# A change to a kernel

A Trainium2 kernel in Tile for eight cores. Each change is traced through the code before it is run; then its result is given, and at the end why.

## The inputs

From the reference program:

~~~python
kernel_name = 'mk_adj_ffn_d2_adj_r2_33fd1d'
~~~

The reference program's inputs, by name, type and shape, before any split over the cores:

~~~text
x: bfloat16 [128, 64, 128]
adj: bfloat16 [128, 64, 64]
L0_gnn_weight: bfloat16 [128, 128]
L0_gnn_bias: bfloat16 [128]
L0_ffn_ln1_w: bfloat16 [128]
L0_ffn_ln2_w: bfloat16 [128]
L0_ffn_wq: bfloat16 [128, 128]
L0_ffn_wk: bfloat16 [64, 128]
L0_ffn_wv: bfloat16 [64, 128]
L0_ffn_wo: bfloat16 [128, 128]
L0_ffn_router_w: bfloat16 [8, 128]
L0_ffn_w1: bfloat16 [8, 341, 128]
L0_ffn_w2: bfloat16 [8, 128, 341]
L0_ffn_w3: bfloat16 [8, 341, 128]
L1_gnn_weight: bfloat16 [128, 128]
L1_gnn_bias: bfloat16 [128]
L1_ffn_router_w1: bfloat16 [128, 64]
L1_ffn_router_b1: bfloat16 [64]
L1_ffn_router_w2: bfloat16 [64, 6]
L1_ffn_router_b2: bfloat16 [6]
L1_ffn_expert_w1: bfloat16 [6, 128, 128]
L1_ffn_expert_b1: bfloat16 [6, 128]
L1_ffn_expert_w2: bfloat16 [6, 128, 128]
L1_ffn_expert_b2: bfloat16 [6, 128]
L1_ffn_expert_w3: bfloat16 [6, 128, 128]
L1_ffn_expert_b3: bfloat16 [6, 128]
~~~

## The kernel

This version passes the check below.

~~~python
import numpy as np
import ml_dtypes
import concourse.bass as bass
import concourse.tile as tile
from concourse import mybir
from concourse.libnrt import PhysicalAddress, get_dma_mask_from_physical, logical_to_physical_core_id
FP32 = mybir.dt.float32
FP16 = mybir.dt.float16
BF16 = mybir.dt.bfloat16
ALU = mybir.AluOpType
ACT = mybir.ActivationFunctionType
AX = mybir.AxisListType
LATE = (0,)
NT = 8
def input_shard_spec():
    s = ("core_a", "core_b", "hbm")
    return {"x": (s, None, None), "adj": (s, None, None)}
def _tables():
    inv = 1.0 / 10000.0 ** (np.arange(0, 32, 2, dtype=np.float32) / 32)
    fr = np.outer(np.arange(64, dtype=np.float32), inv)
    emb = np.concatenate([fr, fr], -1)
    blk = np.concatenate([np.cos(emb).T, np.sin(emb).T], 0)
    cs = np.concatenate([blk, blk], 0).astype(np.float32)
    f32 = np.concatenate(
        [cs / np.sqrt(np.float32(32.0)), cs], 1
    ).astype(np.float32)
    t = np.arange(128) % 64
    c = np.arange(64)
    neg = np.float32(-1e30)
    m1 = np.where(c[None, :] > t[:, None], neg, 0.0)
    m2 = np.where(t[:, None] > c[None, :], neg, 0.0)
    b16 = np.concatenate([np.eye(128), m1, m2], 1).astype(ml_dtypes.bfloat16)
    dup = np.zeros((128, 128), np.float32)
    for k in range(128):
        for m in range(128):
            if k // 64 == m // 64 and k % 32 == m % 32:
                dup[k, m] = 1.0
    sel = np.zeros((128, 16, 128), np.float32)
    for i in range(16):
        sel[i, i, 0:64] = -1.0
        sel[32 + i, i, 64:128] = -1.0
    h16 = np.concatenate([np.eye(128), dup], 1).astype(np.float16)
    sel8 = np.zeros((64, 8, 128), np.float32)
    for i in range(8):
        sel8[i, i, :] = 1.0
    s16 = np.concatenate([sel[0:64].reshape(64, 2048), sel8.reshape(64, 1024)], 1).astype(np.float16)
    return f32, b16, h16, s16
def kernel(tc: tile.TileContext, ins: dict, outs: list) -> None:
    nc = tc.nc
    out = outs[0]
    ins = {k: v[tuple(slice(None) for _ in v.shape)] for k, v in ins.items()}
    out = out[:, :, :]
    f32_np, b16_np, h16_np, s16_np = _tables()
    f32_d = nc.inline_tensor(f32_np, name="tabf32")
    b16_d = nc.inline_tensor(b16_np, name="tabb16")
    h16_d = nc.inline_tensor(h16_np, name="tabh16")
    s16_d = nc.inline_tensor(s16_np, name="tabs16")
    from contextlib import ExitStack
    with ExitStack() as ctx:
        wp = ctx.enter_context(tc.sbuf_pool(name="wp", bufs=1))
        sp = ctx.enter_context(tc.sbuf_pool(name="sp", bufs=4))
        mp = ctx.enter_context(tc.sbuf_pool(name="mp", bufs=4))
        dp = ctx.enter_context(tc.tile_pool(name="dp", bufs=4, space=bass.MemoryType.DRAM))
        ps = ctx.enter_context(tc.psum_pool(name="ps", bufs=1))
        BUFS = {"m0": 2, "m1": 2, "f": 2, "y": 1, "yb": 1}
        def bank(shape, dt, name, tag):
            return ps.tile(shape, dt, name=name, tag=tag, bufs=BUFS[tag])
        x_sb = wp.tile([128, NT, 128], BF16, name="x_sb")
        xv = ins["x"].flatten_outer_dims().rearrange("(j p) c -> p j c", p=128)
        ab = wp.tile([128, NT, 128], BF16, name="ab")
        adj_v = ins["adj"].rearrange("(j b) n m -> b n j m", b=2)
        tb16 = wp.tile([128, 256], BF16, name="tb16")
        th16 = wp.tile([128, 256], FP16, name="th16")
        tf32 = wp.tile([128, 128], FP32, name="tf32")
        g0w = wp.tile([128, 128], BF16, name="g0w")
        bias0 = wp.tile([1, 128], BF16, name="bias0")
        lnw_b = wp.tile([128, 1], BF16, name="lnw_b")
        nc.sync.dma_start(out=x_sb[:, 0:2, :], in_=xv[:, 0:2, :])
        nc.scalar.dma_start(out=ab[0:64, :, 0:64], in_=adj_v[0])
        nc.sync.dma_start(out=ab[64:128, :, 64:128], in_=adj_v[1])
        nc.scalar.dma_start(out=tb16[:], in_=b16_d[:, :])
        nc.vector.memset(ab[0:64, :, 64:128], 0.0)
        nc.vector.memset(ab[64:128, :, 0:64], 0.0)
        nc.sync.dma_start(out=x_sb[:, 2:8, :], in_=xv[:, 2:8, :])
        nc.gpsimd.dma_start(out=g0w[:], in_=ins["L0_gnn_weight"][:, :])
        nc.gpsimd.dma_start(out=bias0[:], in_=ins["L0_gnn_bias"].unsqueeze(0))
        nc.scalar.dma_start(out=th16[:], in_=h16_d[:, :])
        nc.gpsimd.dma_start(out=lnw_b[:], in_=ins["L0_ffn_ln1_w"].unsqueeze(1))
        nc.scalar.dma_start(out=tf32[:], in_=f32_d[:, :])
        identb, mask1, mask2 = tb16[:, 0:128], tb16[:, 128:192], tb16[:, 192:256]
        identh, duph = th16[:, 0:128], th16[:, 128:256]
        csq, csk = tf32[:, 0:64], tf32[:, 64:128]
        wqT = wp.tile([128, 1, 128], BF16, name="wqT")
        wkT = wp.tile([128, 1, 64], BF16, name="wkT")
        wvT = wp.tile([128, 1, 64], BF16, name="wvT")
        woT = wp.tile([128, 1, 128], BF16, name="woT")
        nc.sync.dma_start_transpose(wqT[:], ins["L0_ffn_wq"][:, :])
        nc.sync.dma_start_transpose(wkT[:], ins["L0_ffn_wk"][:, :])
        nc.sync.dma_start_transpose(wvT[:], ins["L0_ffn_wv"][:, :])
        nc.sync.dma_start_transpose(woT[:], ins["L0_ffn_wo"][:, :])
        ts16 = wp.tile([64, 3072], FP16, name="ts16")
        nc.sync.dma_start(out=ts16[:], in_=s16_d[:, :])
        selh = ts16[:, 0:2048].rearrange("p (i m) -> p i m", i=16)
        sel8 = ts16[0:8, 2048:3072].rearrange("p (i m) -> p i m", i=8)
        ln2b = wp.tile([128, 128], BF16, name="ln2b")
        nc.gpsimd.dma_start(out=ln2b[:], in_=ins["L0_ffn_ln2_w"].partition_broadcast(128))
        rwT = wp.tile([128, 8], BF16, name="rwT")
        nc.gpsimd.dma_start(out=rwT[:], in_=ins["L0_ffn_router_w"].rearrange("e c -> c e"))
        w1T = wp.tile([128, 1, 2720], BF16, name="w1T")
        w3T = wp.tile([128, 1, 2720], BF16, name="w3T")
        w2T = wp.tile([128, 3, 1024], BF16, name="w2T")
        w1f = ins["L0_ffn_w1"].flatten_outer_dims()
        w3f = ins["L0_ffn_w3"].flatten_outer_dims()
        w2f = ins["L0_ffn_w2"].flatten_outer_dims()
        t1 = wp.tile([128, 1, 128], BF16, name="t1")
        t3 = wp.tile([128, 1, 128], BF16, name="t3")
        nc.sync.dma_start_transpose(w1T[:, :, 0:2720], w1f[0:2720, :])
        nc.sync.dma_start_transpose(w3T[:, :, 0:2720], w3f[0:2720, :])
        nc.sync.dma_start_transpose(w2T[:, 0:2, :], w2f[:, 0:256])
        nc.sync.dma_start_transpose(w2T[:, 2:3, :], w2f[:, 213:341])
        nc.sync.dma_start_transpose(t1[:], w1f[2600:2728, :])
        nc.sync.dma_start_transpose(t3[:], w3f[2600:2728, :])
        g1w = wp.tile([128, 128], BF16, name="g1w")
        nc.sync.dma_start(out=g1w[:], in_=ins["L1_gnn_weight"][:, :])
        bias1 = wp.tile([128, 128], BF16, name="bias1")
        nc.sync.dma_start(out=bias1[:], in_=ins["L1_gnn_bias"].partition_broadcast(128))
        r1w = wp.tile([128, 64], BF16, name="r1w")
        nc.sync.dma_start(out=r1w[:], in_=ins["L1_ffn_router_w1"][:, :])
        r2w = wp.tile([65, 8], BF16, name="r2w")
        nc.gpsimd.memset(r2w[0:64, 6:8], 0.0)
        nc.gpsimd.memset(r2w[64:65, 6:8], -1e30)
        nc.sync.dma_start(out=r2w[0:64, 0:6], in_=ins["L1_ffn_router_w2"][:, :])
        nc.sync.dma_start(out=r2w[64:65, 0:6], in_=ins["L1_ffn_router_b2"].unsqueeze(0))
        rb1_b = wp.tile([64, 1], BF16, name="rb1_b")
        nc.sync.dma_start(out=rb1_b[:], in_=ins["L1_ffn_router_b1"].unsqueeze(1))
        eb_b = wp.tile([128, 2, 6], BF16, name="eb_b")
        nc.sync.dma_start(out=eb_b[:, 0, :], in_=ins["L1_ffn_expert_b1"].rearrange("e h -> h e"))
        nc.sync.dma_start(out=eb_b[:, 1, :], in_=ins["L1_ffn_expert_b2"].rearrange("e h -> h e"))
        b3 = wp.tile([6, 128], BF16, name="b3")
        nc.sync.dma_start(out=b3[:], in_=ins["L1_ffn_expert_b3"][:, :])
        e1 = wp.tile([128, 6, 128], BF16, name="e1")
        e2 = wp.tile([128, 6, 128], BF16, name="e2")
        e3 = wp.tile([128, 6, 128], BF16, name="e3")
        nc.sync.dma_start(out=e1[:], in_=ins["L1_ffn_expert_w1"].rearrange("e d h -> d e h"))
        nc.sync.dma_start(out=e2[:], in_=ins["L1_ffn_expert_w2"].rearrange("e d h -> d e h"))
        nc.sync.dma_start(out=e3[:], in_=ins["L1_ffn_expert_w3"].rearrange("e d h -> d e h"))
        nhalf = wp.tile([128, 16], FP32, name="nhalf")
        nc.gpsimd.memset(nhalf[:], -0.5)
        ones1 = wp.tile([128, 128], BF16, name="ones1")
        nc.gpsimd.memset(ones1[:], 1.0)
        lnw = wp.tile([128, 1], FP32, name="lnw")
        nc.gpsimd.tensor_copy(lnw[:], lnw_b[:])
        wpj = wp.tile([128, 6, 2, 32], BF16, name="wpj")
        q_src = wqT[:, 0, :].rearrange("c (a b d) -> c a b d", a=2, b=2)
        q_dst = wpj[:, 0:4, :, :].rearrange("c (b a) r d -> c a b r d", a=2, b=2)
        k_src = wkT[:, 0, :].rearrange("c (k d) -> c k d", k=2)
        k_dst = wpj[:, 4:6, :, :]
        for a in range(2):
            nc.gpsimd.tensor_copy(q_dst[:, a, :, 0, :], q_src[:, a])
            nc.gpsimd.tensor_scalar(q_dst[:, a, :, 1, 0:16], q_src[:, a, :, 16:32], -1.0, None, ALU.mult)
            nc.gpsimd.tensor_copy(q_dst[:, a, :, 1, 16:32], q_src[:, a, :, 0:16])
        nc.gpsimd.tensor_copy(k_dst[:, :, 0, :], k_src)
        nc.gpsimd.tensor_scalar(k_dst[:, :, 1, 0:16], k_src[:, :, 16:32], -1.0, None, ALU.mult)
        nc.gpsimd.tensor_copy(k_dst[:, :, 1, 16:32], k_src[:, :, 0:16])
        adjT = wp.tile([128, NT, 128], BF16, name="adjT")
        for hf in range(4):
            pt = bank([128, 2, 128], BF16, "pt", ("m0", "m1", "f", "yb")[hf])
            for t in range(2):
                nc.tensor.transpose(pt[:, t, :], ab[:, hf * 2 + t, :], identb)
            nc.scalar.copy(adjT[:, hf * 2 : hf * 2 + 2, :], pt[:])
        def rsqrt(dst, var, eps, n, nm, mul=1.0):
            tmp = sp.tile([128, n], FP32, name="rst_" + nm)
            nc.vector.tensor_scalar(tmp[:], var, mul, eps, ALU.mult, ALU.add)
            nc.gpsimd.tensor_tensor(dst, tmp[:], nhalf[:, 0:n], ALU.pow)
        def stats(src_tiles, n, nm):
            mv = sp.tile([128, n, 2], FP32, name="mv_" + nm)
            st = sp.tile([128, n, 6], FP32, name="st_" + nm)
            for t in range(n):
                nc.vector.bn_stats(st[:, t, :], src_tiles[t])
                nc.vector.bn_aggr(mv[:, t, :], st[:, t, :])
            return mv
        def small(n, nm, k=8):
            return sp.tile([128, n, k], FP32, name=nm)
        def bc(ap, n, k=8):
            return ap.broadcast_to([128, n, k])
        def exp_from(pl, n, nm):
            m8 = small(n, "m8_" + nm)
            for t in range(n):
                nc.vector.max(m8[:, t, :], pl[:, t, :])
            l = small(n, "l_" + nm)
            nc.vector.tensor_tensor(l[:], pl[:], bc(m8[:, :, 0:1], n), ALU.subtract)
            th = small(n, "th_" + nm)
            nc.scalar.activation(th[:], l[:], ACT.Tanh, scale=0.5)
            msk = small(n, "msk_" + nm)
            nc.vector.tensor_tensor(msk[:], pl[:], bc(m8[:, :, 1:2], n), ALU.is_ge)
            e = small(n, "e_" + nm)
            nc.vector.tensor_scalar(e[:], th[:], -1.0, 1.0, ALU.mult, ALU.add)
            nc.vector.reciprocal(e[:], e[:])
            nc.vector.scalar_tensor_tensor(e[:], th[:], 1.0, e[:], ALU.add, ALU.mult)
            z = small(n, "z_" + nm, 1)
            nc.vector.tensor_reduce(z[:, :, 0], e[:], axis=AX.X, op=ALU.add)
            em = small(n, "em_" + nm)
            nc.vector.tensor_tensor(em[:], e[:], msk[:], ALU.mult)
            s = small(n, "s_" + nm, 1)
            nc.vector.tensor_reduce(s[:, :, 0], em[:], axis=AX.X, op=ALU.add)
            return l, msk, em, z, s
        late = {}
        x1 = wp.tile([128, NT, 128], FP32, name="x1")
        acc = wp.tile([128, NT, 128], FP32, name="acc")
        flT = wp.tile([128, NT * 128], FP16, name="flT")
        flS = wp.tile([128, 8, NT * 128], FP16, name="flS")
        def front(hf):
            n = 2
            j0 = hf * n
            A = B = ("m0", "m1", "f", "yb")[hf]
            xs = [x_sb[:, j0 + t, :] for t in range(n)]
            mv = stats(xs, n, "a")
            rs = sp.tile([128, n], FP32, name="rs_a")
            rsqrt(rs[:], mv[:, :, 1], 1e-5, n, "a")
            xn = sp.tile([128, n, 128], FP16, name="xn")
            for t in range(n):
                nc.vector.tensor_scalar(
                    xn[:, t, :], xs[t], mv[:, t, 0:1], rs[:, t : t + 1], ALU.subtract, ALU.mult
                )
            pa = bank([128, n * 128], FP32, "pa", A)
            for t in range(n):
                nc.tensor.matmul(
                    pa[:, t * 128 : (t + 1) * 128], lhsT=xn[:, t, :], rhs=adjT[:, j0 + t, :], start=True, stop=True
                )
            ax = sp.tile([128, n * 128], FP16, name="ax")
            nc.scalar.copy(ax[:], pa[:])
            p1 = bank([128, n, 128], FP32, "p1", A)
            nc.tensor.matmul(
                p1[:], lhsT=identb, rhs=x_sb[:, j0 : j0 + n, :], start=True, stop=False, skip_group_check=True
            )
            nc.tensor.matmul(
                p1[:], lhsT=ones1[0:1, :], rhs=bias0[:].unsqueeze(1).broadcast_to([1, n, 128]), start=False, stop=False,
                skip_group_check=True,
            )
            for t in range(n):
                nc.tensor.matmul(
                    p1[:, t, :], lhsT=ax[:, t * 128 : (t + 1) * 128], rhs=g0w[:], start=False, stop=True,
                    skip_group_check=True,
                )
            mv = stats([p1[:, t, :] for t in range(n)], n, "b")
            x1h = x1[:, j0 : j0 + n, :]
            nc.scalar.copy(x1h, p1[:])
            r2 = sp.tile([128, 2, n], FP32, name="r2")
            tmp = sp.tile([128, 2, n], FP32, name="r2t")
            nc.vector.tensor_scalar(tmp[:, 1, :], mv[:, :, 1], 1.0 + 1e-6, 1e-11, ALU.mult, ALU.add)
            nc.vector.tensor_scalar(tmp[:, 0, :], mv[:, :, 1], 1e-5, None, ALU.add)
            nc.gpsimd.tensor_tensor(r2[:, 1, :], tmp[:, 1, :], nhalf[:, 0:n], ALU.pow)
            nc.gpsimd.tensor_tensor(r2[:, 0, :], tmp[:, 0, :], nhalf[:, 0:n], ALU.pow)
            h = sp.tile([128, n, 128], FP16, name="h")
            y = sp.tile([128, n, 128], FP32, name="y")
            for t in range(n):
                nc.vector.tensor_scalar(
                    h[:, t, :], p1[:, t, :], mv[:, t, 0:1], r2[:, 1, t : t + 1], ALU.subtract, ALU.mult
                )
            for t in range(n):
                nc.gpsimd.tensor_scalar(
                    y[:, t, :], x1[:, j0 + t, :], mv[:, t, 0:1], r2[:, 0, t : t + 1], ALU.subtract, ALU.mult
                )
            ph = bank([128, n * 128], FP16, "ph", A)
            for t in range(n):
                nc.tensor.transpose(ph[:, t * 128 : (t + 1) * 128], h[:, t, :], identh)
            hT = sp.tile([128, n * 128], FP16, name="hT")
            nc.scalar.activation(hT[:], ph[:], ACT.Copy, scale=lnw[:])
            qk = []
            for i, (nm, tab) in enumerate((("kc", csk), ("qa", csq), ("qb", csq))):
                j = (4, 0, 2)[i]
                pq = bank([128, n * 2, 64], FP32, "pq_" + nm, (A, B, A)[i])
                nc.tensor.matmul(pq[:], lhsT=wpj[:, j : j + 2, :, :], rhs=hT[:], start=True, stop=True)
                o = sp.tile([128, n * 2, 64], FP16, name="r_" + nm)
                nc.vector.tensor_tensor(o[:], pq[:], tab.unsqueeze(1).broadcast_to([128, n * 2, 64]), ALU.mult)
                qk.append(o)
            kc, qa, qb = qk
            pkd = bank([128, n * 2, 64], FP32, "pkd", B)
            nc.tensor.matmul(pkd[:], lhsT=duph, rhs=kc[:], start=True, stop=True)
            kd = sp.tile([128, n * 2, 64], FP16, name="kd")
            nc.scalar.copy(kd[:], pkd[:])
            pv = bank([128, n, 64], FP32, "pv", A)
            for t in range(n):
                nc.tensor.matmul(
                    pv[:, t, :], lhsT=hT[:, t * 128 : (t + 1) * 128], rhs=wvT[:, 0, :], start=True, stop=True
                )
            v = sp.tile([128, n, 2, 33], FP16, name="v")
            nc.gpsimd.memset(v[:, :, :, 32:33], 1.0)
            nc.scalar.copy(v[:, :, :, 0:32], pv[:].rearrange("p t (k d) -> p t k d", k=2))
            qt = (qa, qb)
            mx = sp.tile([128, n, 4], FP16, name="mx")
            s1 = []
            for kv in range(2):
                p = bank([128, n, 2, 64], FP32, "s1_%d" % kv, (A, B)[kv])
                nc.tensor.matmul(
                    p[:], lhsT=identb, rhs=mask1.unsqueeze(1).broadcast_to([128, 2 * n, 64]), start=True, stop=False,
                    skip_group_check=True,
                )
                s1.append(p)
            for kv in range(2):
                for t in range(n):
                    for b in range(2):
                        for hh in range(2):
                            nc.tensor.matmul(
                                s1[kv][64 * b : 64 * b + 64, t, hh, :],
                                lhsT=qt[hh][64 * kv : 64 * kv + 64, 2 * t + b, :],
                                rhs=kd[64 * kv : 64 * kv + 64, 2 * t + b, :],
                                start=False,
                                stop=True,
                                skip_group_check=True,
                            )
            for kv in range(2):
                nc.vector.tensor_reduce(
                    mx[:, :, 2 * kv : 2 * kv + 2], s1[kv][:], axis=AX.X, op=ALU.max
                )
            pm = bank([128, 64], FP16, "pm", A)
            mxf = mx[:].rearrange("p a b -> p (a b)")
            for b in range(2):
                nc.tensor.transpose(
                    pm[32 * b : 32 * b + 4 * n, :], mxf[64 * b : 64 * b + 64, :], identh[64 * b : 64 * b + 64, 64 * b : 64 * b + 64]
                )
            mT = sp.tile([64, 64], FP16, name="mT")
            nc.gpsimd.memset(mT[:], 0.0)
            for b in range(2):
                nc.scalar.copy(mT[32 * b : 32 * b + 4 * n, :], pm[32 * b : 32 * b + 4 * n, :])
            s2 = []
            for kv in range(2):
                p = bank([128, n, 2, 64], FP32, "s2_%d" % kv, (A, B)[kv])
                nc.tensor.matmul(
                    p[:], lhsT=identb, rhs=mask2.unsqueeze(1).broadcast_to([128, 2 * n, 64]), start=True, stop=False,
                    skip_group_check=True,
                )
                s2.append(p)
            for kv in range(2):
                for t in range(n):
                    for b in range(2):
                        for hh in range(2):
                            nc.tensor.matmul(
                                s2[kv][64 * b : 64 * b + 64, t, hh, :],
                                lhsT=kd[64 * kv : 64 * kv + 64, 2 * t + b, :],
                                rhs=qt[hh][64 * kv : 64 * kv + 64, 2 * t + b, :],
                                start=False,
                                stop=False,
                                skip_group_check=True,
                            )
            for kv in range(2):
                for t in range(n):
                    for hh in range(2):
                        nc.tensor.matmul(
                            s2[kv][:, t, hh, :],
                            lhsT=selh[:, t * 4 + 2 * kv + hh, :],
                            rhs=mT[:],
                            start=False,
                            stop=True,
                            skip_group_check=True,
                        )
            pe = []
            for kv in range(2):
                e = sp.tile([128, n, 2, 64], FP16, name="pe_%d" % kv)
                nc.scalar.activation(e[:], s2[kv][:], ACT.Exp)
                pe.append(e)
            yn = sp.tile([128, n, 4, 32], FP16, name="yn")
            rc = sp.tile([128, n, 4, 1], FP32, name="rc")
            for tp in range(n // 2):
                py = bank([128, 2, 4, 33], FP32, "py_%d" % tp, (A, B)[tp % 2])
                tt = slice(2 * tp, 2 * tp + 2)
                for b in range(2):
                    for t in range(2):
                        for hd in range(4):
                            nc.tensor.matmul(
                                py[64 * b : 64 * b + 64, t, hd, :],
                                lhsT=pe[hd // 2][64 * b : 64 * b + 64, 2 * tp + t, hd % 2, :],
                                rhs=v[64 * b : 64 * b + 64, 2 * tp + t, hd // 2, :],
                                start=True,
                                stop=True,
                                skip_group_check=True,
                            )
                nc.vector.reciprocal(rc[:, tt], py[:, :, :, 32:33])
                nc.vector.tensor_tensor(
                    yn[:, tt], py[:, :, :, 0:32], rc[:, tt].broadcast_to([128, 2, 4, 32]), ALU.mult
                )
            pyt = bank([128, n, 128], FP16, "pyt", B)
            for t in range(n):
                nc.tensor.transpose(pyt[:, t, :], yn[:, t, :, :].rearrange("p h d -> p (h d)"), identh)
            yT = sp.tile([128, n, 128], FP16, name="yT")
            nc.scalar.copy(yT[:], pyt[:])
            po = bank([128, n, 128], FP32, "po", A)
            for t in range(n):
                nc.tensor.matmul(po[:, t, :], lhsT=yT[:, t, :], rhs=woT[:, 0, :], start=True, stop=True)
            x3 = sp.tile([128, n, 128], FP32, name="x3")
            nc.vector.tensor_tensor(x3[:], po[:], y[:], ALU.add)
            ssq = sp.tile([128, n], FP32, name="ssq")
            junk = sp.tile([128, 128], BF16, name="junk")
            for t in range(n):
                nc.scalar.activation(junk[:], x3[:, t, :], ACT.Square, accum_out=ssq[:, t : t + 1])
            rs3 = sp.tile([128, n], FP32, name="rs3")
            rsqrt(rs3[:], ssq[:], 1e-6, n, "s", mul=1.0 / 128)
            fl = sp.tile([128, n, 128], FP32, name="fl")
            for t in range(n):
                nc.vector.scalar_tensor_tensor(
                    fl[:, t, :], x3[:, t, :], rs3[:, t : t + 1], ln2b[:], ALU.mult, ALU.mult
                )
            hl = sp.tile([128, 2, n, 128], FP16, name="hl")
            nc.scalar.copy(hl[:, 0], fl[:])
            nc.vector.tensor_tensor(hl[:, 1], fl[:], hl[:, 0], ALU.subtract)
            pf = bank([128, 2, n * 128], FP16, "pf", A)
            for i in range(2):
                for t in range(n):
                    nc.tensor.transpose(pf[:, i, t * 128 : (t + 1) * 128], hl[:, i, t, :], identh)
            flTh = flT[:, j0 * 128 : (j0 + n) * 128]
            nc.scalar.copy(flTh, pf[:, 0])
            lo = sp.tile([128, n * 128], FP16, name="lo")
            nc.vector.tensor_copy(lo[:], pf[:, 1])
            pl = bank([128, n, 8], FP32, "pl", B)
            for t in range(n):
                tk = slice(t * 128, (t + 1) * 128)
                nc.tensor.matmul(pl[:, t, :], lhsT=flTh[:, tk], rhs=rwT[:], start=True, stop=False)
                nc.tensor.matmul(pl[:, t, :], lhsT=lo[:, tk], rhs=rwT[:], start=False, stop=True)
            late["f%d" % hf] = nc.gpsimd.tensor_tensor(acc[:, j0 : j0 + n, :], x1h, x3[:], ALU.add)
            l, msk, em, z, s = exp_from(pl, n, "a")
            nc.vector.scalar_tensor_tensor(s[:], z[:], 1e-9, s[:], ALU.mult, ALU.add)
            nc.vector.reciprocal(s[:], s[:])
            if hf in LATE:
                wl = sp.tile([128, n, 8], FP32, name="wl")
                nc.vector.tensor_tensor(wl[:], em[:], bc(s[:], n), ALU.mult)
                late["w%d" % hf] = wl
                return
            w8 = sp.tile([128, n, 8], FP16, name="w8")
            nc.vector.tensor_tensor(w8[:], em[:], bc(s[:], n), ALU.mult)
            if hf == 1:
                wT = rows(w8, n, A, "a")
                for e in range(0, 8, 2):
                    pb = bank([128, 2, n * 128], FP32, "pb_a", A)
                    for u in range(2):
                        nc.tensor.matmul(pb[:, u, :], lhsT=sel8[:, e + u, :], rhs=wT[:], start=True, stop=True)
                    nc.vector.tensor_tensor(
                        flS[:, e : e + 2, j0 * 128 : (j0 + n) * 128], pb[:],
                        flTh.unsqueeze(1).broadcast_to([128, 2, n * 128]), ALU.mult,
                    )
            else:
                wb = spread(w8, n, 8, A, "a")
                for e in range(8):
                    dst = flS[:, e, j0 * 128 : (j0 + n) * 128]
                    (nc.vector if e % 2 == 0 else nc.gpsimd).tensor_tensor(dst, flTh, wb[:, e, :], ALU.mult)
        def rows(w, n, tag, nm):
            pw = bank([8, n * 128], FP16, "pw_" + nm, tag)
            for t in range(n):
                nc.tensor.transpose(pw[:, t * 128 : (t + 1) * 128], w[:, t, :], identh)
            wT = sp.tile([8, n * 128], FP16, name="wT_" + nm)
            nc.scalar.copy(wT[:], pw[:])
            return wT
        def spread(w, n, k, tag, nm, wT=None):
            if wT is None:
                wT = rows(w, n, tag, nm)
            d = dp.tile([k, n * 128], FP16, name="d_" + nm)
            nc.sync.dma_start(out=d[:], in_=wT[0:k, :])
            wb = sp.tile([128, k, n * 128], FP16, name="wb_" + nm)
            for i in range(0, k, k // 2):
                nc.sync.dma_start(
                    out=wb[:, i : i + k // 2, :].rearrange("p k m -> p (k m)"),
                    in_=d[i : i + k // 2, :].rearrange("k m -> (k m)").partition_broadcast(128),
                )
            return wb
        OFF = (0, 128, 213)
        KR = (128, 85, 128)
        def hid(w, tail, e, k):
            if e == 7 and k == 2:
                return tail[:, 0, :]
            o = 341 * e + OFF[k]
            return w[:, 0, o : o + 128]
        ybank = {}
        def moe0(g):
            tok = slice(g * 256, (g + 1) * 256)
            scaled = g in LATE
            if scaled:
                y2 = bank([128, 2, 2, 128], FP32, "y2", "y")
            else:
                y = bank([128, 2, 128], FP32, "y", "y")
                ybank[g] = y
            for pr in range(12):
                h1 = bank([128, 2, 256], FP32, "h1", "m0")
                h3 = bank([128, 2, 256], FP32, "h3", "m1")
                for u in range(2):
                    e, k = divmod(pr * 2 + u, 3)
                    nc.tensor.matmul(h1[:, u, :], lhsT=hid(w1T, t1, e, k), rhs=flT[:, tok], start=True, stop=True)
                for u in range(2):
                    e, k = divmod(pr * 2 + u, 3)
                    nc.tensor.matmul(
                        h3[:, u, :], lhsT=hid(w3T, t3, e, k), rhs=flT[:, tok] if scaled else flS[:, e, tok],
                        start=True, stop=True,
                    )
                sl = mp.tile([128, 2, 256], BF16, name="sl")
                nc.scalar.activation(sl[:], h1[:], ACT.Silu)
                hq = mp.tile([128, 2, 256], BF16, name="hq")
                nc.vector.tensor_tensor(hq[:], h3[:], sl[:], ALU.mult)
                for u in range(2):
                    i = pr * 2 + u
                    e, k = divmod(i, 3)
                    for t in range(2):
                        nc.tensor.matmul(
                            y2[:, e % 2, t, :] if scaled else y[:, t, :],
                            lhsT=hq[0 : KR[k], u, t * 128 : (t + 1) * 128],
                            rhs=w2T[0 : KR[k], k, e * 128 : (e + 1) * 128],
                            start=(k == 0 if scaled else i == 0) and t == 0,
                            stop=k == 2 if scaled else i == 23,
                            skip_group_check=True,
                        )
                    if scaled and k == 2:
                        for t in range(2):
                            nc.vector.scalar_tensor_tensor(
                                acc[:, 2 * g + t, :], y2[:, e % 2, t, :], late["w%d" % g][:, t, e : e + 1],
                                acc[:, 2 * g + t, :], ALU.mult, ALU.add,
                            )
        ob = wp.tile([128, NT, 128], BF16, name="ob")
        def back(g):
            n = 2
            j0 = n * g
            last = g == 3
            flip = [0]
            def F():
                flip[0] ^= 1
                return ("m0", "m1")[flip[0]] if last else "f"
            xin = acc[:, j0 : j0 + n, :]
            if g not in LATE:
                nc.vector.tensor_tensor(xin, ybank[g][:], xin, ALU.add)
            mv = stats([acc[:, j0 + t, :] for t in range(n)], n, "c")
            rs = sp.tile([128, n], FP32, name="rs_c")
            rsqrt(rs[:], mv[:, :, 1], 1e-5, n, "c")
            nc.vector.tensor_tensor(rs[:], rs[:], dinv[:, j0 : j0 + n], ALU.mult)
            xn = sp.tile([128, n, 128], BF16, name="xn_c")
            for t in range(n):
                nc.vector.tensor_scalar(
                    xn[:, t, :], acc[:, j0 + t, :], mv[:, t, 0:1], rs[:, t : t + 1], ALU.subtract, ALU.mult
                )
            xb = sp.tile([128, n, 128], FP32, name="xb_c")
            late[g] = nc.gpsimd.tensor_tensor(xb[:], xin, bias1[:].unsqueeze(1).broadcast_to([128, n, 128]), ALU.add)
            pa = bank([128, n * 128], FP32, "pa_c", F())
            for t in range(n):
                nc.tensor.matmul(
                    pa[:, t * 128 : (t + 1) * 128], lhsT=xn[:, t, :], rhs=adjT[:, j0 + t, :], start=True, stop=True
                )
            ax = sp.tile([128, n * 128], BF16, name="ax_c")
            nc.scalar.copy(ax[:], pa[:])
            p1 = bank([128, n, 128], FP32, "p1_c", F())
            for t in range(n):
                nc.tensor.matmul(p1[:, t, :], lhsT=ax[:, t * 128 : (t + 1) * 128], rhs=g1w[:], start=True, stop=True)
            x5 = sp.tile([128, n, 128], FP32, name="x5")
            for t in range(n):
                nc.vector.scalar_tensor_tensor(
                    x5[:, t, :], p1[:, t, :], dinv[:, j0 + t : j0 + t + 1], xb[:, t, :], ALU.mult, ALU.add
                )
            mv = stats([x5[:, t, :] for t in range(n)], n, "d")
            rs = sp.tile([128, n], FP32, name="rs_d")
            rsqrt(rs[:], mv[:, :, 1], 1e-5, n, "d")
            xn = sp.tile([128, n, 128], FP16, name="xn_d")
            for t in range(n):
                nc.vector.tensor_scalar(
                    xn[:, t, :], x5[:, t, :], mv[:, t, 0:1], rs[:, t : t + 1], ALU.subtract, ALU.mult
                )
            px = bank([128, n * 128], FP16, "px", F())
            for t in range(n):
                nc.tensor.transpose(px[:, t * 128 : (t + 1) * 128], xn[:, t, :], identh)
            xT = sp.tile([128, n * 128], FP16, name="xT")
            nc.scalar.copy(xT[:], px[:])
            pr = bank([64, n * 128], FP32, "pr", F())
            nc.tensor.matmul(pr[:], lhsT=r1w[:], rhs=xT[:], start=True, stop=True)
            rh = sp.tile([65, n * 128], FP16, name="rh")
            nc.gpsimd.memset(rh[64:65, :], 1.0)
            nc.scalar.activation(rh[0:64, :], pr[:], ACT.Relu, bias=rb1[:])
            pl = bank([128, n, 8], FP32, "pl_c", F())
            for t in range(n):
                nc.tensor.matmul(pl[:, t, :], lhsT=rh[:, t * 128 : (t + 1) * 128], rhs=r2w[:], start=True, stop=True)
            l, msk, em, z, s = exp_from(pl, n, "c")
            nc.vector.reciprocal(z[:], z[:])
            nc.vector.scalar_tensor_tensor(s[:], s[:], 2.0, z[:], ALU.subtract, ALU.mult)
            th = small(n, "th2", 1)
            nc.scalar.activation(th[:], s[:], ACT.Tanh, scale=-0.5)
            nc.vector.tensor_scalar(s[:], th[:], -0.5, 0.5, ALU.mult, ALU.add)
            nc.vector.tensor_tensor(msk[:], msk[:], bc(s[:], n), ALU.mult)
            nc.vector.scalar_tensor_tensor(l[:], l[:], 0.0, bc(th[:], n), ALU.is_ge, ALU.mult)
            w6 = sp.tile([128, n, 8], FP16, name="w6")
            nc.vector.tensor_tensor(w6[:], msk[:], l[:], ALU.add)
            a2s = []
            for pr in range(3):
                q1 = bank([128, 2, n * 128], FP32, "q1", F())
                a1 = mp.tile([128, 2, n * 128], BF16, name="a1")
                a2 = mp.tile([128, 2, n * 128], BF16, name="a2")
                for u in range(2):
                    nc.tensor.matmul(q1[:, u, :], lhsT=e1[:, 2 * pr + u, :], rhs=xT[:], start=True, stop=True)
                for u in range(2):
                    e = 2 * pr + u
                    nc.scalar.activation(a1[:, u, :], q1[:, u, :], ACT.Relu, bias=eb[:, 0, e : e + 1])
                q2 = bank([128, 2, n * 128], FP32, "q2", F())
                for u in range(2):
                    nc.tensor.matmul(q2[:, u, :], lhsT=e2[:, 2 * pr + u, :], rhs=a1[:, u, :], start=True, stop=True)
                for u in range(2):
                    e = 2 * pr + u
                    nc.scalar.activation(a2[:, u, :], q2[:, u, :], ACT.Relu, bias=eb[:, 1, e : e + 1])
                a2s.append(a2)
            wT = rows(w6, n, F(), "c")
            if not last:
                wb = spread(None, n, 6, None, "c", wT)
            yb = bank([128, n, 128], FP32, "yb", "y" if last else "yb")
            for t in range(n):
                nc.tensor.matmul(
                    yb[:, t, :], lhsT=wT[0:6, t * 128 : (t + 1) * 128], rhs=b3[:], start=t == 0, stop=False,
                    skip_group_check=True,
                )
            for pr in range(3):
                a3 = mp.tile([128, 2, n * 128], BF16, name="a3")
                if last:
                    pb = bank([128, 2, n * 128], FP32, "pb", F())
                    for u in range(2):
                        nc.tensor.matmul(pb[:, u, :], lhsT=sel8[:, 2 * pr + u, :], rhs=wT[:], start=True, stop=True)
                    nc.vector.tensor_tensor(a3[:], pb[:], a2s[pr][:], ALU.mult)
                else:
                    (nc.vector if pr != 1 else nc.gpsimd).tensor_tensor(
                        a3[:], a2s[pr][:], wb[:, 2 * pr : 2 * pr + 2, :], ALU.mult
                    )
                for u in range(2):
                    e = 2 * pr + u
                    for t in range(n):
                        nc.tensor.matmul(
                            yb[:, t, :], lhsT=a3[:, u, t * 128 : (t + 1) * 128], rhs=e3[:, e, :], start=False,
                            stop=e == 5, skip_group_check=True,
                        )
            nc.vector.tensor_tensor(ob[:, j0 : j0 + n, :], yb[:], x5[:], ALU.add)
        for hf in range(4):
            with nc.named_scope("F%d" % hf):
                front(hf)
        def behind(inst, key):
            tc.add_manual_dep(
                inst.ins, late[key].ins.name,
                mybir.DependencyInfo(mybir.DependencyClass.NoSync, mybir.DependencyReason.DATA),
                reason="issue order",
            )
        rb1 = wp.tile([64, 1], FP32, name="rb1")
        behind(nc.gpsimd.tensor_copy(rb1[:], rb1_b[:]), "f3")
        eb = wp.tile([128, 2, 6], FP32, name="eb")
        behind(nc.gpsimd.tensor_copy(eb[:], eb_b[:]), "f3")
        dsum = bank([128, NT], FP32, "dsum", "y")
        for t in range(NT):
            nc.tensor.matmul(dsum[:, t : t + 1], lhsT=adjT[:, t, :], rhs=ones1[:, 0:1], start=True, stop=True)
        dinv = wp.tile([128, NT], FP32, name="dinv")
        nc.vector.tensor_scalar(dinv[:], dsum[:], 1e-5, None, ALU.add)
        behind(nc.gpsimd.tensor_tensor(dinv[:], dinv[:], nhalf[:, 0:NT], ALU.pow), "f3")
        cuts = ((0, 4), (4, 6), (6, 8))
        every = [wp.tile([128, 8, b - a, 128], BF16, name="every%d" % i) for i, (a, b) in enumerate(cuts)]
        flat = [e[:].rearrange("p r j c -> p r (j c)") for e in every]
        ov = out.flatten_outer_dims().rearrange("(r j p) c -> p r j c", r=8, p=128)
        def mine(i):
            a, b = cuts[i]
            return ob[:, a:b, :].rearrange("p j c -> p (j c)")
        def store(i, j, eng):
            eng.dma_start(out=ov[:, :, cuts[i][0] + j, :], in_=every[i][:, :, j, :])
        def scoped(nm, fn, g):
            with nc.named_scope("%s%d" % (nm, g)):
                fn(g)
        scoped("M", moe0, 0)
        scoped("B", back, 0)
        scoped("M", moe0, 1)
        scoped("B", back, 1)
        scoped("M", moe0, 2)
        groups = [list(range(8))]
        tc.hold_ready_signals(groups, behind=late[1].ins)
        with tc.collective(replica_groups=groups, shared_outs=[e[:] for e in every], sems=3) as cc:
            def share(i):
                inc = cc.remote_dma_broadcast_einops(
                    flat[i], mine(i), remote_sem=cc.sems[i], repeat="R p f -> S p R f"
                )
                cc.wait_inc(cc.sems[i], inc, acquire=[every[i][:]])
            share(0)
            for j in range(4):
                store(0, j, nc.sync)
            scoped("B", back, 2)
            scoped("M", moe0, 3)
            scoped("B", back, 3)
            def send(i, engines, stores):
                for arm in tc.SwitchCoreId(engines):
                    rank = arm.logical % 8
                    root = logical_to_physical_core_id(arm.logical - rank, arm.node_id_4)
                    to = PhysicalAddress.from_phys(root, node_id=arm.node_id_4)
                    mask = get_dma_mask_from_physical(arm.pa.phys, root)
                    cc.remote_dma(
                        flat[i][:, rank, :], mine(i), remote_sem=cc.sems[i],
                        pid=to.pnc, routing_id=to.rid, dma_engine_mask=mask,
                    )
                    if rank == 0:
                        n = 0
                        for r in range(8):
                            src = logical_to_physical_core_id(arm.logical + r, arm.node_id_4)
                            n += get_dma_mask_from_physical(src, root).bit_count()
                        cc.wait_inc(cc.sems[i], n, acquire=[every[i][:]])
                        for j, eng in enumerate(stores):
                            store(i, j, eng)
            send(1, [mybir.EngineType.Pool, mybir.EngineType.SP], (nc.sync, nc.sync))
            send(2, [mybir.EngineType.Pool, mybir.EngineType.SP, mybir.EngineType.Activation], (nc.sync, nc.scalar))
~~~

## The check

Each version is built for the chip and then run in the instruction-level simulator with its race detector on. The run must end, and the outputs must be finite and agree with the reference within bounds. A version can fail by a data race, a semaphore race, a deadlock, NaN or inf, wrong values, a read of memory that it has not written, or a refusal by the build. The simulator fills memory that was never written with NaN and refuses most reads of bytes that still belong to an earlier tile. Tile gives a tile its slot at its first write; tiles of one tag take their slots in the order in which the code first writes them, while other ready work may be reordered; a deadlock over slots is found when the kernel is built.

## Change 1, to the kernel above

~~~diff
--- before.py
+++ after.py
@@ -21,9 +21,6 @@
     emb = np.concatenate([fr, fr], -1)
     blk = np.concatenate([np.cos(emb).T, np.sin(emb).T], 0)
     cs = np.concatenate([blk, blk], 0).astype(np.float32)
-    f32 = np.concatenate(
-        [cs / np.sqrt(np.float32(32.0)), cs], 1
-    ).astype(np.float32)
     t = np.arange(128) % 64
     c = np.arange(64)
     neg = np.float32(-1e30)
@@ -44,7 +41,7 @@
     for i in range(8):
         sel8[i, i, :] = 1.0
     s16 = np.concatenate([sel[0:64].reshape(64, 2048), sel8.reshape(64, 1024)], 1).astype(np.float16)
-    return f32, b16, h16, s16
+    return cs, b16, h16, s16
 def kernel(tc: tile.TileContext, ins: dict, outs: list) -> None:
     nc = tc.nc
     out = outs[0]
@@ -62,7 +59,7 @@
         mp = ctx.enter_context(tc.sbuf_pool(name="mp", bufs=4))
         dp = ctx.enter_context(tc.tile_pool(name="dp", bufs=4, space=bass.MemoryType.DRAM))
         ps = ctx.enter_context(tc.psum_pool(name="ps", bufs=1))
-        BUFS = {"m0": 2, "m1": 2, "f": 2, "y": 1, "yb": 1}
+        BUFS = {"m0": 2, "m1": 2, "fa": 1, "fb": 1, "y": 1, "yb": 1}
         def bank(shape, dt, name, tag):
             return ps.tile(shape, dt, name=name, tag=tag, bufs=BUFS[tag])
         x_sb = wp.tile([128, NT, 128], BF16, name="x_sb")
@@ -71,7 +68,7 @@
         adj_v = ins["adj"].rearrange("(j b) n m -> b n j m", b=2)
         tb16 = wp.tile([128, 256], BF16, name="tb16")
         th16 = wp.tile([128, 256], FP16, name="th16")
-        tf32 = wp.tile([128, 128], FP32, name="tf32")
+        tf32 = wp.tile([128, 64], FP32, name="tf32")
         g0w = wp.tile([128, 128], BF16, name="g0w")
         bias0 = wp.tile([1, 128], BF16, name="bias0")
         lnw_b = wp.tile([128, 1], BF16, name="lnw_b")
@@ -89,7 +86,7 @@
         nc.scalar.dma_start(out=tf32[:], in_=f32_d[:, :])
         identb, mask1, mask2 = tb16[:, 0:128], tb16[:, 128:192], tb16[:, 192:256]
         identh, duph = th16[:, 0:128], th16[:, 128:256]
-        csq, csk = tf32[:, 0:64], tf32[:, 64:128]
+        cs = tf32[:]
         wqT = wp.tile([128, 1, 128], BF16, name="wqT")
         wkT = wp.tile([128, 1, 64], BF16, name="wkT")
         wvT = wp.tile([128, 1, 64], BF16, name="wvT")
@@ -164,7 +161,7 @@
         nc.gpsimd.tensor_copy(k_dst[:, :, 1, 16:32], k_src[:, :, 0:16])
         adjT = wp.tile([128, NT, 128], BF16, name="adjT")
         for hf in range(4):
-            pt = bank([128, 2, 128], BF16, "pt", ("m0", "m1", "f", "yb")[hf])
+            pt = bank([128, 2, 128], BF16, "pt", ("m0", "fa", "fb", "yb")[hf])
             for t in range(2):
                 nc.tensor.transpose(pt[:, t, :], ab[:, hf * 2 + t, :], identb)
             nc.scalar.copy(adjT[:, hf * 2 : hf * 2 + 2, :], pt[:])
@@ -212,7 +209,7 @@
         def front(hf):
             n = 2
             j0 = hf * n
-            A = B = ("m0", "m1", "f", "yb")[hf]
+            A, B = (("m0", "m1"), ("fa", "fa"), ("fb", "fb"), ("yb", "yb"))[hf]
             xs = [x_sb[:, j0 + t, :] for t in range(n)]
             mv = stats(xs, n, "a")
             rs = sp.tile([128, n], FP32, name="rs_a")
@@ -266,20 +263,22 @@
                 nc.tensor.transpose(ph[:, t * 128 : (t + 1) * 128], h[:, t, :], identh)
             hT = sp.tile([128, n * 128], FP16, name="hT")
             nc.scalar.activation(hT[:], ph[:], ACT.Copy, scale=lnw[:])
-            qk = []
-            for i, (nm, tab) in enumerate((("kc", csk), ("qa", csq), ("qb", csq))):
-                j = (4, 0, 2)[i]
-                pq = bank([128, n * 2, 64], FP32, "pq_" + nm, (A, B, A)[i])
-                nc.tensor.matmul(pq[:], lhsT=wpj[:, j : j + 2, :, :], rhs=hT[:], start=True, stop=True)
-                o = sp.tile([128, n * 2, 64], FP16, name="r_" + nm)
-                nc.vector.tensor_tensor(o[:], pq[:], tab.unsqueeze(1).broadcast_to([128, n * 2, 64]), ALU.mult)
-                qk.append(o)
-            kc, qa, qb = qk
-            pkd = bank([128, n * 2, 64], FP32, "pkd", B)
-            nc.tensor.matmul(pkd[:], lhsT=duph, rhs=kc[:], start=True, stop=True)
+            pq = bank([128, 2, n * 2, 64], FP32, "pq", B)
+            for i, j in enumerate((4, 0)):
+                nc.tensor.matmul(pq[:, i], lhsT=wpj[:, j : j + 2, :, :], rhs=hT[:], start=True, stop=True)
+            kq = sp.tile([128, 2, n * 2, 64], FP16, name="kq")
+            nc.vector.tensor_tensor(
+                kq[:], pq[:], cs.unsqueeze(1).unsqueeze(1).broadcast_to([128, 2, n * 2, 64]), ALU.mult
+            )
+            qa = kq[:, 1]
+            pq = bank([128, 2, n * 2, 64], FP32, "pq2", A)
+            nc.tensor.matmul(pq[:, 0], lhsT=wpj[:, 2:4, :, :], rhs=hT[:], start=True, stop=True)
+            nc.tensor.matmul(pq[:, 1], lhsT=duph, rhs=kq[:, 0], start=True, stop=True)
             kd = sp.tile([128, n * 2, 64], FP16, name="kd")
-            nc.scalar.copy(kd[:], pkd[:])
-            pv = bank([128, n, 64], FP32, "pv", A)
+            nc.scalar.mul(kd[:], pq[:, 1], 1.0 / 32.0**0.5)
+            qb = sp.tile([128, n * 2, 64], FP16, name="qb")
+            nc.vector.tensor_tensor(qb[:], pq[:, 0], cs.unsqueeze(1).broadcast_to([128, n * 2, 64]), ALU.mult)
+            pv = bank([128, n, 64], FP32, "pv", B)
             for t in range(n):
                 nc.tensor.matmul(
                     pv[:, t, :], lhsT=hT[:, t * 128 : (t + 1) * 128], rhs=wvT[:, 0, :], start=True, stop=True
@@ -289,30 +288,26 @@
             nc.scalar.copy(v[:, :, :, 0:32], pv[:].rearrange("p t (k d) -> p t k d", k=2))
             qt = (qa, qb)
             mx = sp.tile([128, n, 4], FP16, name="mx")
-            s1 = []
-            for kv in range(2):
-                p = bank([128, n, 2, 64], FP32, "s1_%d" % kv, (A, B)[kv])
-                nc.tensor.matmul(
-                    p[:], lhsT=identb, rhs=mask1.unsqueeze(1).broadcast_to([128, 2 * n, 64]), start=True, stop=False,
-                    skip_group_check=True,
-                )
-                s1.append(p)
+            s1 = bank([128, 2, n, 2, 64], FP32, "s1", A)
+            nc.tensor.matmul(
+                s1[:], lhsT=identb, rhs=mask1.unsqueeze(1).broadcast_to([128, 4 * n, 64]), start=True, stop=False,
+                skip_group_check=True,
+            )
             for kv in range(2):
                 for t in range(n):
                     for b in range(2):
                         for hh in range(2):
                             nc.tensor.matmul(
-                                s1[kv][64 * b : 64 * b + 64, t, hh, :],
+                                s1[64 * b : 64 * b + 64, kv, t, hh, :],
                                 lhsT=qt[hh][64 * kv : 64 * kv + 64, 2 * t + b, :],
                                 rhs=kd[64 * kv : 64 * kv + 64, 2 * t + b, :],
                                 start=False,
                                 stop=True,
                                 skip_group_check=True,
                             )
-            for kv in range(2):
-                nc.vector.tensor_reduce(
-                    mx[:, :, 2 * kv : 2 * kv + 2], s1[kv][:], axis=AX.X, op=ALU.max
-                )
+            nc.vector.tensor_reduce(
+                mx[:].rearrange("p t (k h) -> p k t h", k=2), s1[:], axis=AX.X, op=ALU.max
+            )
             pm = bank([128, 64], FP16, "pm", A)
             mxf = mx[:].rearrange("p a b -> p (a b)")
             for b in range(2):
@@ -323,20 +318,17 @@
             nc.gpsimd.memset(mT[:], 0.0)
             for b in range(2):
                 nc.scalar.copy(mT[32 * b : 32 * b + 4 * n, :], pm[32 * b : 32 * b + 4 * n, :])
-            s2 = []
-            for kv in range(2):
-                p = bank([128, n, 2, 64], FP32, "s2_%d" % kv, (A, B)[kv])
-                nc.tensor.matmul(
-                    p[:], lhsT=identb, rhs=mask2.unsqueeze(1).broadcast_to([128, 2 * n, 64]), start=True, stop=False,
-                    skip_group_check=True,
-                )
-                s2.append(p)
+            s2 = bank([128, 2, n, 2, 64], FP32, "s2", B)
+            nc.tensor.matmul(
+                s2[:], lhsT=identb, rhs=mask2.unsqueeze(1).broadcast_to([128, 4 * n, 64]), start=True, stop=False,
+                skip_group_check=True,
+            )
             for kv in range(2):
                 for t in range(n):
                     for b in range(2):
                         for hh in range(2):
                             nc.tensor.matmul(
-                                s2[kv][64 * b : 64 * b + 64, t, hh, :],
+                                s2[64 * b : 64 * b + 64, kv, t, hh, :],
                                 lhsT=kd[64 * kv : 64 * kv + 64, 2 * t + b, :],
                                 rhs=qt[hh][64 * kv : 64 * kv + 64, 2 * t + b, :],
                                 start=False,
@@ -347,7 +339,7 @@
                 for t in range(n):
                     for hh in range(2):
                         nc.tensor.matmul(
-                            s2[kv][:, t, hh, :],
+                            s2[:, kv, t, hh, :],
                             lhsT=selh[:, t * 4 + 2 * kv + hh, :],
                             rhs=mT[:],
                             start=False,
@@ -357,7 +349,7 @@
             pe = []
             for kv in range(2):
                 e = sp.tile([128, n, 2, 64], FP16, name="pe_%d" % kv)
-                nc.scalar.activation(e[:], s2[kv][:], ACT.Exp)
+                nc.scalar.activation(e[:], s2[:, kv], ACT.Exp)
                 pe.append(e)
             yn = sp.tile([128, n, 4, 32], FP16, name="yn")
             rc = sp.tile([128, n, 4, 1], FP32, name="rc")
@@ -519,7 +511,7 @@
             flip = [0]
             def F():
                 flip[0] ^= 1
-                return ("m0", "m1")[flip[0]] if last else "f"
+                return ("m0", "m1")[flip[0]] if last else ("fa", "fb")[g % 2]
             xin = acc[:, j0 : j0 + n, :]
             if g not in LATE:
                 nc.vector.tensor_tensor(xin, ybank[g][:], xin, ALU.add)
~~~

### Trace

**Step 1, the hunks in order.**
- `_tables` returns `cs`; `tf32` shrinks to [128, 64], and `csq`/`csk` become `cs`.
- `BUFS`: `f` (2) becomes `fa` (1) and `fb` (1).
- `pt`: tags become m0, fa, fb, yb.
- `front`: A,B = m0/m1, fa/fa, fb/fb, yb/yb.
- Three `pq_*` tiles and `pkd` become `pq` (tag B) and `pq2` (tag A); the 1/√32 moves to `kd`; `pv` moves to B.
- `s1` and `s2` become one tile each over both `kv`; there is one `tensor_reduce`.
- `pe` reads `s2[:, kv]`; `F()` returns fa or fb by `g % 2`.

**Step 2, table and scale.** `blk` stacks cos (32 rows) and sin (32 rows), and doubling gives [128, 64] fp32, the shape of `tf32`. `nc.scalar.dma_start(out=tf32[:], ...)` fills all of it before use. No `csq` or `csk` remains. Scores were (q·cs/√32)·(k·cs). Now q carries `cs`, and `kd` gets `1.0 / 32.0**0.5`. Both s1 and s2 use `kd` with `qt`, so the factor enters each exactly once, and the maximum subtracted through `mT` has the same scale. Values agree up to rounding.

**Step 3, banks.** 2+2+1+1+1+1 = 8 banks. `pq`, `pq2`, `s1` and `s2` are each 2·4·64·4 = 2048 bytes, exactly one bank. The mask matmul streams 8·64 = 512 columns, at the limit for one matmul.

**Step 4, does the second `start=True` in `pq` harm the first half?** `pq[:, 0]` is finished by one matmul; the second clears bits, not data, as the Trainium skill's PSUM page states. Nothing accumulates onto `pq[:, 0]` later. The same holds for `pq2`, whose halves are the qb projection and the duph product. Indices: j = 4 is k, 0 is qa, 2 is qb, as before.

**Step 5, operands.** The kq multiply takes one PSUM input and one SBUF input. Its broadcast operand has free dims [0,2],[0,4],[1,64], three in number. `kd` is a ScalarE read of PSUM written as fp16 to SBUF. `kq[:, 0]` is contiguous, 256 columns.
The reduce reads [128,2,2,2,64], whose free dims are contiguous, and writes a view with steps k:2, t:4, h:1. Element (k,t,h) lands at `mx[:, t, 2k+h]`, the place the old slices used. `selh[:, t*4 + 2*kv + hh]` picks the same rows.

**Step 6, can readers and writers collide in `pq2`?** ScalarE reads `pq[:, 1]` while VectorE reads `pq[:, 0]`, one bank. Both matmuls are traced before either reader. Tile serializes any same-bank pair of two engines within a tensor, read against read included, so kd and qb are ordered. Likewise the exp of `s2[:, 0]` waits for the matmuls into `s2[:, 1]`.

**Step 7, slots with one buffer, hf = 1, all on fa.** The order is pt, pa, p1, ph, pq, pq2, pv, s1, pm, s2, py, pyt, po, pf, pl, pw, then four `pb_a`.
- pq2 waits for pq's only reader, the kq multiply, which needs nothing from pq2.
- pv waits for kd and qb; neither needs pv.
- s1 waits for the v copy; pm waits for the reduce.
- s2's mask matmul waits for the two mT copies out of pm, and the later selh matmuls need that same mT: forward only.
- py waits for both exps; pl waits for `flTh` and `lo`.

No tile's release needs a later tile. For hf = 0, m0 carries pa, p1, ph, pq2, s1, pm, py, po, pf, and m1 carries pq, pv, s2, pyt, pl, with two slots each.

**Step 8, `back` with one slot.** g = 0 and 2 use fb, g = 1 uses fa; g = 3 keeps m0/m1. The chain is pa→ax→p1→x5→px→xT→pr→rh→pl→exp_from, then q1→a1→q2→a2 three times, then pw. q2 needs a1, whose two activations are q1's last reads. For the first trip q1 waits for pl's `is_ge`; for the last trip pw waits for a2. All forward. `yb` sits in tag `yb`, or `y` for g = 3, apart from the chain's tags. Front(2) finishes on fb without needing back(0), and front(1) without back(1), so no cycle across tags appears. The collective section is unchanged.

**Step 9, row tiles in one bank.** Formerly kv = 0 and kv = 1 wrote separate tiles. Now `s1[64*b : 64*b+64, kv, t, hh, :]` takes lhsT from rows 0–63 for kv = 0 and rows 64–127 for kv = 1, all into one bank. The PSUM page warns that different row tiles of one tiling mode in one bank × quadrant collide when simultaneous, and Tile gives two TensorE instructions queue order only.
The boundary by hand, as (row, column) array tiles: kv0 ends (0,0),(0,0),(0,64),(0,64); kv1 begins (64,0),(64,0),(64,64),(64,64).
- Adjacent pair (0,64) then (64,0): the bank is shared but the quadrants differ. `py` already has this pattern at its b boundary.
- For the same column half, the last (0,0) and the first (64,0) have two matmuls on one array tile, (0,64), between them. The second of those cannot stream until the first has, and the first began after the last (0,0). All stream 64 columns.
- The last (0,64) and the first (64,64) are likewise separated by two (64,0) matmuls.

With starts and completions in program order, as the TensorE page states, same-quadrant streams appear not to overlap. This is a timing argument, not a semaphore. A detector that demands an explicit order between row tiles could refuse it; the printed lines hold no such order.

**Step 10, s2's tail.** After kv1's (64,64) matmuls, selh matmuls from rows 0–63 with 128 output columns write all partitions of the same bank. The old `s2[1]` also received row-64 matmuls and then row-0 selh ones, but four selh matmuls into `s2[0]` stood between. Now the first selh matmul follows directly, into `s2[:, 0, 0, 0]`. Its column span is 128, so it is a different tiling mode; the skill's measured collision concerns one mode, and it does not say for two. It also waits for mT, through pm and two ScalarE copies. That wait orders nothing after s2's kv matmuls, though. The question stays partly open.

**Step 11, accumulation.** The `start=True` mask matmul covers 512 columns × 128 partitions, so every bit is set. Later writes with `start=False` add. Disjoint (kv, t, hh) columns mean no element is summed twice.

**Step 12, weighing.** Values, slots, space and operand rules all close. The one live risk is step 9 with step 10: both row tiles sharing one bank without a semaphore, which would appear as a PSUM conflict. The riskiest new access is `s1[64 * b : 64 * b + 64, kv, t, hh, :]`; the `for kv` / `for b` loop order, which puts two same-tile matmuls between same-quadrant writers, closes it by issue and completion order. The forecast is a pass, with a bank conflict as the main alternative.

Verdict before the run: it passes the check (chance of passing: 64 in 100).

### Result

The version failed with a data race.

~~~text
concourse.bass_interp.WorkerRaceCondition: Worker process crashed during simulation: 1 (exit code 1), 2 (exit code 1), 3 (exit code 1), 4 (exit code 1), 5 (exit code 1), 6 (exit code 1), 7 (exit code 1), 8 (exit code 1)
Worker 1 raised bass_rust.PsumBankConflict: PSUM bank conflict (core 0): PE WRITE(s1_282) and the earlier PE WRITE(s1_282) both use PSUM bank 1, partitions 0-31, and nothing orders them: the earlier instruction is PE instruction #118 and engine PE is only synchronized with PE instructions through #100. PSUM collision: two Tensor Engine matmuls from different row tiles (stationary operands at SBUF partitions 0 and 64, tiling mode 64x64) write the same PSUM bank quadrant (partitions 0-63 and 0-63) without ordering. The PE array runs different row tiles of one tiling mode concurrently; on trn2 th [cut]
Prior Instruction I-289 :  PE Matmult out=[dt.float32@s1_282_set+192:[[512, 64], [1, 64]]] in=[dt.float16@kd_271_set+128:[[256, 64], [1, 64]], dt.float16@qb_273_set+128:[[256, 64], [1, 64]]] start_tensor_calc=False stop_tensor_calc=True tile_size=(64, 64) tile_position=(0, 0) ldweights=False  layer=timed_kernel/F0
Current Instruction I-292 :  PE Matmult out=[dt.float32@s1_282_set+256:[[512, 64], [1, 64]]] in=[dt.float16@kd_271_set+16384:[[256, 64], [1, 64]], dt.float16@kq_266_set+33024:[[512, 64], [1, 64]]] start_tensor_calc=False stop_tensor_calc=True tile_size=(64, 64) tile_position=(64, 0) ldweights=False  layer=timed_kernel/F0
Prior Instruction Traceback:
File "kernel.py", line 622, in kernel
front(hf)
File "kernel.py", line 300, in front
nc.tensor.matmul(
~~~

## Trying a fix

Step 9 names it: I-289 ends kv = 0 at `s1` offset 192 on row tile 0; I-292 opens kv = 1 at 256 on row tile 64, in the same bank, with only queue order. Step 10's `s2` shares the slip. Each `kv` needs its own bank-sized tile.

~~~diff
--- before.py
+++ after.py
@@ -289,9 +289,12 @@
             qt = (qa, qb)
             mx = sp.tile([128, n, 4], FP16, name="mx")
-            s1 = bank([128, 2, n, 2, 64], FP32, "s1", A)
-            nc.tensor.matmul(
-                s1[:], lhsT=identb, rhs=mask1.unsqueeze(1).broadcast_to([128, 4 * n, 64]), start=True, stop=False,
-                skip_group_check=True,
-            )
+            s1 = []
+            for kv in range(2):
+                p = bank([128, n, 2, 64], FP32, "s1_%d" % kv, (A, B)[kv])
+                nc.tensor.matmul(
+                    p[:], lhsT=identb, rhs=mask1.unsqueeze(1).broadcast_to([128, 2 * n, 64]), start=True, stop=False,
+                    skip_group_check=True,
+                )
+                s1.append(p)
             for kv in range(2):
                 for t in range(n):
@@ -299,5 +302,5 @@
                         for hh in range(2):
                             nc.tensor.matmul(
-                                s1[64 * b : 64 * b + 64, kv, t, hh, :],
+                                s1[kv][64 * b : 64 * b + 64, t, hh, :],
                                 lhsT=qt[hh][64 * kv : 64 * kv + 64, 2 * t + b, :],
                                 rhs=kd[64 * kv : 64 * kv + 64, 2 * t + b, :],
@@ -306,7 +309,8 @@
                                 skip_group_check=True,
                             )
-            nc.vector.tensor_reduce(
-                mx[:].rearrange("p t (k h) -> p k t h", k=2), s1[:], axis=AX.X, op=ALU.max
-            )
+            for kv in range(2):
+                nc.vector.tensor_reduce(
+                    mx[:, :, 2 * kv : 2 * kv + 2], s1[kv][:], axis=AX.X, op=ALU.max
+                )
             pm = bank([128, 64], FP16, "pm", A)
             mxf = mx[:].rearrange("p a b -> p (a b)")
@@ -319,9 +323,12 @@
             for b in range(2):
                 nc.scalar.copy(mT[32 * b : 32 * b + 4 * n, :], pm[32 * b : 32 * b + 4 * n, :])
-            s2 = bank([128, 2, n, 2, 64], FP32, "s2", B)
-            nc.tensor.matmul(
-                s2[:], lhsT=identb, rhs=mask2.unsqueeze(1).broadcast_to([128, 4 * n, 64]), start=True, stop=False,
-                skip_group_check=True,
-            )
+            s2 = []
+            for kv in range(2):
+                p = bank([128, n, 2, 64], FP32, "s2_%d" % kv, (A, B)[kv])
+                nc.tensor.matmul(
+                    p[:], lhsT=identb, rhs=mask2.unsqueeze(1).broadcast_to([128, 2 * n, 64]), start=True, stop=False,
+                    skip_group_check=True,
+                )
+                s2.append(p)
             for kv in range(2):
                 for t in range(n):
@@ -329,5 +336,5 @@
                         for hh in range(2):
                             nc.tensor.matmul(
-                                s2[64 * b : 64 * b + 64, kv, t, hh, :],
+                                s2[kv][64 * b : 64 * b + 64, t, hh, :],
                                 lhsT=kd[64 * kv : 64 * kv + 64, 2 * t + b, :],
                                 rhs=qt[hh][64 * kv : 64 * kv + 64, 2 * t + b, :],
@@ -340,5 +347,5 @@
                     for hh in range(2):
                         nc.tensor.matmul(
-                            s2[:, kv, t, hh, :],
+                            s2[kv][:, t, hh, :],
                             lhsT=selh[:, t * 4 + 2 * kv + hh, :],
                             rhs=mT[:],
@@ -350,5 +357,5 @@
             for kv in range(2):
                 e = sp.tile([128, n, 2, 64], FP16, name="pe_%d" % kv)
-                nc.scalar.activation(e[:], s2[:, kv], ACT.Exp)
+                nc.scalar.activation(e[:], s2[kv][:], ACT.Exp)
                 pe.append(e)
             yn = sp.tile([128, n, 4, 32], FP16, name="yn")
~~~

The kv = 0 and kv = 1 score matmuls, on row tiles 0 and 64, now write different live tiles, hence different banks; on `fa`, `fb` and `yb` the second tile waits for the first one's reader. The total stays at 8 banks. The new risk is a slot deadlock there, since both mask matmuls precede the scores, but the passing kernel had this order on one-slot `yb`. The merged `pq` tiles stay; a later fault hidden by the early stop is the remaining doubt. Chance of passing: 88 in 100.

The patched version passed the check.

The run confirms the split: no bank conflict is left for `s1` or `s2`, and the 8 banks still serve every slot. It was not run on a chip. I-289 does not end kv = 0: it is the last b = 0 matmul at t = 1, and two with b = 1 follow. Nor are the split tiles bank-sized: each holds 1024 bytes per partition and is padded to a bank of its own. The fault is cured; given up are the merged `s1` and `s2` and the single reduce. No run tested the `s2` hunks alone.

## Why change 1 failed

The rule, from the message and the PSUM page: different row tiles of one tiling mode may not write one bank quadrant without synchronization, and Tile gives two TensorE instructions queue order only. Before the change `s1[kv]` were two tiles: either two banks, or one slot whose reuse waits for the first tile's `tensor_reduce`.

A chip is exposed too: the PSUM page measured error 1004 for such overlapping writes of at least 4 fp32 columns, and these have 64. Whether this exact pair overlaps on silicon is not run.

The trace in hindsight. Step 9 found the very pair, "the last (0,0) and the first (64,0) have two matmuls on one array tile, (0,64), between them", and then closed it by timing: streams "appear not to overlap". It took in-order start and completion on PE for an ordering, although it had itself quoted the warning about row tiles. Step 12 repeated the closure.

Step 8 swapped the tags: `("fa", "fb")[g % 2]` gives fa to g = 0 and 2 and fb to g = 1. Its no-cycle finding does not change.

Step 10's doubt, row-0 `selh` matmuls after row-64 ones in `s2`, was not reached by the first run. The patched version still has both kinds in `s2[1]`, and it passes. The kv loop over the merged `s2` carried the step 9 fault as well, which step 10 did not say.

To carry over. When PSUM tiles are merged, list the start partitions of the stationary operands of all matmuls into each bank quadrant. Two row tiles of one tiling mode there need a synchronization between them; program order and matmuls in between do not count.
